# Gated cross-attention block followed by a ternary-weight quantised feed-forward layer

A Trainium2 kernel in raw Bass, and a series of changes to it. Each change is traced through the code, then its result is given.

The kernel is hand-synchronised: five engine programs run side by side, and counted semaphores such as `pnorm_ready` or `fr_ready` order every cross-engine read and write. Eight batches pass through a software pipeline in which TensorE makes projections, scores and values in PSUM banks. VectorE takes row maxima and statistics, ScalarE runs the activations, and Pool does roots, scaling and rounding. The softmax weights sit in the two halves of `prob`, are scaled in place by `rsum`, and for the middle batches (`by_blocks`) are partly transposed by VectorE's `turn_blocks`. While the last batches run, the feed-forward stage is prepared by `prep_mean`, `prep_root`, `center`, `prep_max`, `prep_scale` and `prep_quant`, linked by `fvar_ready`, `fr_ready`, `y_ready` and `fqs_ready`. Within one engine, a `Tally` counts chained steps so that each one waits for the step it reads.

## The inputs

The reference program's inputs, by name, type and shape:

~~~text
x: float32 [8, 256, 512]
ctx_2048: float32 [8, 256, 512]
g_xattn: float32 [1]
g_ffn: float32 [1]
L0_xattn_theta_w: float32 [128, 256]
L0_xattn_theta_b: float32 [128]
L0_xattn_phi_w: float32 [128, 256]
L0_xattn_phi_b: float32 [128]
L0_xattn_g_w: float32 [128, 256]
L0_xattn_g_b: float32 [128]
L0_xattn_ln_gamma: float32 [128, 512]
L0_xattn_ln_beta: float32 [128, 512]
L0_xattn_out_w: float32 [256, 128]
L0_xattn_out_b: float32 [256]
L0_ffn_w1: float32 [2048, 512]
L0_ffn_w2: float32 [2048, 512]
L0_ffn_w3: float32 [512, 2048]
~~~

## The kernel

This version passes the check below. Parts that the changes do not touch are left out, as marked.

~~~python
from contextlib import ExitStack
import concourse.bass as bass
from concourse import mybir
F32 = mybir.dt.float32
BF16 = mybir.dt.bfloat16
F32R = mybir.dt.float32r
ALU = mybir.AluOpType
ACT = mybir.ActivationFunctionType
AX_X = mybir.AxisListType.X
P = 128
ROUND = 1.5 * 2.0 ** 23
LN_EPS = 1e-5
RMS_EPS = 1e-6
QUANT_EPS = 1e-5
QMAX = 127.0
class Tally:
    def __init__(self, sem):
        self.sem, self.n = sem, 0
    def inc(self, ins):
        ins.then_inc(self.sem, 1)
        self.n += 1
    def wait(self, eng):
        eng.wait_ge(self.sem, self.n)
def gated_cross_attention_bitffn(nc, x, ctx_in, pack_a, pack_b, pack_c, w1t, w2t, w3t, out):
    B, D, T = x.shape
    L = pack_b.shape[1] // 4
    FF = w1t.shape[1]
    DH = D // P
    TC = T // P
    NT = B * DH
    NU = NT // 2
    KI = T // P
    KF = FF // P
    FC = FF // 512
    WCOLS = KI * FF
    WCH = WCOLS // 4
    WP = WCOLS // 8
    HF = FF // 2
# ... lines 39 to 44 left out
    with ExitStack() as ctx:
        def sb(name, shape, dt=F32):
            return ctx.enter_context(nc.sbuf_tensor(name, shape, dt))
        def ps(name, shape, dt=F32):
            return ctx.enter_context(nc.psum_tensor(name, shape, dt))
        def sem(name):
            return ctx.enter_context(nc.semaphore(name))
# ... lines 52 to 110 left out
        def turned_h(t):
            if t >= NT - 2:
                return (gs, probT)[t - (NT - 2)][:, :, :].rearrange("p a t -> p (a t)").bitcast(BF16)
            return hT[t % 2]
        xo = [stage[:, 4 * WP + k * T:4 * WP + (k + 1) * T] for k in range(2)]
        def result(t):
            return c_sb[:, 1, t - (NT - 2)] if t >= NT - 2 else xo[t % 2]
# ... lines 118 to 121 left out
        def b_turn(i, c):
            return banks[2] if (i, c) == (B - 1, 2) else banks[4] if i == B - 1 and c == 3 else b_pt[c % 2]
        def by_blocks(i):
            return 1 <= i <= B - 3
        def turn_no(i, c):
            return c + (2 * i + 2 if by_blocks(i) else 0 if i == 0 else 2 * (B - 3) + 4 * (i - (B - 3)))
        def in_rows(i, part):
            return part.rearrange("l (c m) -> l m c", c=TC) if by_blocks(i) else part
        def turned_p(i, c):
            if by_blocks(i) and c >= 2:
                return placed[:, :, (c - 2) * P:(c - 1) * P]
            return c_sb[:, 0, 0] if (i, c) == (B - 1, 2) else probT[:, 0] if i == B - 1 and c == 3 else probT[:, c % 2]
        def b_sc(i, c):
            return banks[(4, 5, 6, 2)[c] if i == 0 else (0, 1, 4 if by_blocks(i - 1) else 0, 2)[c]]
        b_total = banks[6]
        def b_out(i, o):
            if i < B - 2:
                return (banks[5], banks[6])[o]
            return ((banks[2], banks[6]), (banks[6], banks[2]))[i - (B - 2)][o]
        b_dn = [banks[3], banks[7]]
        b_last = [banks[7], banks[0]]
        def b_down(t):
            return banks[6] if t == NT - 2 else b_dn[t % 2]
        pair0, pair1, pair2 = (banks[0], banks[1]), (banks[2], banks[6]), (banks[4], banks[5])
        def up_banks(n):
            if n < 8:
                return (pair0, pair2, pair0, pair2, pair0, pair1, pair2, pair0)[n]
            return (pair2, pair0, pair1)[(n - 8) % 3]
        (pa_loaded, pb_loaded, gw_loaded, pc_loaded, xa_loaded, ca_loaded, ident_made, gates_ready, xvar_ready, xrstd_ready, xn_ready, cb_made,
         xc_made, proj_done, th_ready, ph_ready, g_ready, thl_ready, phl_ready, sc_done, smax_ready, exp_done, rsum_ready,
         pnorm_ready, pT_done, pT_ready, tx_done, lmean_ready, mu_done, dev_ready, var_done, txvar_ready, txrstd_ready,
         gam_done, hn_ready, z_ready, out_done, x2_ready, wabs_done, wpart_ready, wtot_done, winv_ready, wround_done,
         wq_done) = [sem(n) for n in (
            "pa_loaded", "pb_loaded", "gw_loaded", "pc_loaded", "xa_loaded", "ca_loaded", "ident_made", "gates_ready", "xvar_ready",
            "xrstd_ready", "xn_ready", "cb_made", "xc_made", "proj_done", "th_ready", "ph_ready", "g_ready", "thl_ready",
            "phl_ready", "sc_done", "smax_ready", "exp_done", "rsum_ready", "pnorm_ready", "pT_done", "pT_ready", "tx_done",
            "lmean_ready", "mu_done", "dev_ready", "var_done", "txvar_ready", "txrstd_ready", "gam_done", "hn_ready",
            "z_ready", "out_done", "x2_ready", "wabs_done", "wpart_ready", "wtot_done", "winv_ready", "wround_done",
# ... lines 160 to 176 left out
        def piece(k, p, n=1):
            at = (k % 2) * WCOLS + p * WP
            return stage[:, at:at + n * WP]
        @block.sync
        def _(sp):
            def load_x(b):
                sp.dma_start(x2[:, 2 * b * T:2 * (b + 1) * T].rearrange("p (h t) -> p h t", h=DH), x_v[b])\
                    .then_inc(x_loaded[b], 16)
            def load_c(b):
                if b >= 2:
                    sp.wait_ge(xc_made, 2 * (b - 1))
                sp.dma_start(c_sb[:, b % 2], c_v[b]).then_inc(c_loaded[b % 2], 16)
# ... lines 189 to 195 left out
            def move_blocks(i):
                sp.wait_ge(blocks_ready, 2 * i)
                sp.wait_ge(tx_done, i)
                for q in range(4):
                    for k in range(4):
                        sp.dma_start(placed[32 * k:32 * (k + 1), q], blocks[32 * q:32 * (q + 1), 2 * k * P:2 * (k + 1) * P])\
                            .then_inc(blocks_moved, 16)
# ... lines 203 to 240 left out
            def turn_x(u):
                sp.wait_ge(xq_ready, u + 1)
                if u >= 2:
                    sp.wait_ge(up2_done, 8 * (u - 1))
                sp.dma_start_transpose(xT[u % 2].rearrange("p (n r) -> p n r", r=P), xq).then_inc(xT_loaded[u % 2], 16)
# ... lines 246 to 256 left out
            def store(t):
                sp.wait_ge(xo_ready, t + 1)
                sp.dma_start(out_v[:, t:t + 1, :], result(t).rearrange("p (k t) -> p k t", k=1))\
                    .then_inc(xo_free[t % 2], 16)
# ... lines 261 to 277 left out
        def _(pool):
            G = nc.gpsimd
# ... lines 280 to 285 left out
            G.affine_select(out=ident[:, :], in_=ident[:, :], compare_op=ALU.not_equal, fill=1.0, base=0,
                            pattern=[[-1, P]], channel_multiplier=1).then_inc(ident_made, 1)
            def power(dst, src):
                return G.tensor_tensor(dst, src, neghalf[:, 0:src.shape[1]], ALU.pow)
            def x_root(i):
                pool.wait_ge(xvar_ready, 2 * i + 2)
                pool.wait_ge(xn_ready, 2 * i)
                link.inc(G.tensor_scalar(xve[:, :], xmv[:, :, 1], LN_EPS, 1.0, ALU.add, ALU.mult))
                link.wait(pool)
                power(xrs[:, :], xve[:, :]).then_inc(xrstd_ready, 1)
            def x_norm(b):
                pool.wait_ge(xrstd_ready, b + 2)
                pool.wait_ge(proj_done, 3 * b)
                for o in range(DH):
                    G.tensor_scalar(xn[:, o], x2[:, (2 * b + o) * T:(2 * b + o + 1) * T], xmv[:, o, 0:1], xrs[:, o:o + 1],
                                    ALU.subtract, ALU.mult).then_inc(xn_ready, 1)
            def x_root_first():
                for o in range(DH):
                    pool.wait_ge(xvar_ready, o + 1)
                    link.inc(G.tensor_scalar(xve[:, o:o + 1], xmv[:, o, 1:2], LN_EPS, 1.0, ALU.add, ALU.mult))
                    link.wait(pool)
                    power(xrs[:, o:o + 1], xve[:, o:o + 1]).then_inc(xrstd_ready, 1)
            def tx_root(i):
                pool.wait_ge(txvar_ready, i + 1)
                power(tsc[:, 5:6], tsc[:, 4:5]).then_inc(txrstd_ready, 1)
            def normalise(i, chunks=TC):
                pool.wait_ge(rsum_ready, i + 1)
                for c in range(2 if by_blocks(i) else chunks):
                    G.tensor_scalar(prob[:, i % 2, c], prob[:, i % 2, c], rsum[:, c:c + 1], 1.0, ALU.mult, ALU.mult)\
                        .then_inc(pnorm_ready, 1)
            def gated_context(i):
                if i < 2:
                    pool.wait_ge(gates_ready, 1)
                if i == 0:
                    pool.wait_ge(xn_ready, DH)
                pool.wait_ge(proj_done, 3 * i + 1)
                for o in range(DH):
                    at = c_sb[:, i % 2, o]
                    G.tensor_scalar(at, at, biases[:, 3 + o:4 + o], tg[:, 0:1], ALU.add, ALU.mult).then_inc(cb_made, 1)
            def weight_round(k, p):
                if p == 0:
                    pool.wait_ge(winv_ready, k + 1)
                G.tensor_scalar(piece(k, p), piece(k, p), winv[:, 0:1], ROUND, ALU.mult, ALU.add).then_inc(wround_done, 1)
            def rounds(k, lo, hi):
                for p in range(lo, hi):
                    weight_round(k, p)
            def prep_root(u):
                fmv, fsc = fmv_u[:, u % 2], fsc_u[:, u % 2]
                pool.wait_ge(fvar_ready, 2 * u + 2)
                link.inc(G.tensor_scalar(fsc[:, 0], fmv[:, :, 1], LN_EPS, 1.0, ALU.add, ALU.mult))
                link.wait(pool)
                link.inc(power(fsc[:, 1], fsc[:, 0]))
                link.wait(pool)
                link.inc(G.tensor_tensor(fsc[:, 4], fmv[:, :, 1], fsc[:, 1], ALU.mult))
                link.wait(pool)
                link.inc(G.tensor_tensor(fsc[:, 5], fsc[:, 4], fsc[:, 1], ALU.mult))
                link.wait(pool)
                link.inc(G.tensor_scalar(fsc[:, 2], fsc[:, 5], RMS_EPS, 1.0, ALU.add, ALU.mult))
                link.wait(pool)
                link.inc(power(fsc[:, 3], fsc[:, 2]))
                link.wait(pool)
                G.tensor_tensor(fsc[:, 7], fsc[:, 1], fsc[:, 3], ALU.mult).then_inc(fr_ready, 1)
            def prep_quant(u):
                y, fsc = y_sb[u % 2], fsc_u[:, u % 2]
                pool.wait_ge(fqs_ready, 2 * u + 2)
                for k in range(2):
                    link.inc(G.tensor_scalar(y[:, k], y[:, k], fsc[:, 11, k:k + 1], ROUND, ALU.mult, ALU.add))
                if u >= 1:
                    pool.wait_ge(xT_loaded[(u - 1) % 2], 16 * ((u - 1) // 2 + 1))
                link.wait(pool)
                G.tensor_scalar(xq, y[:, :, :].rearrange("p k t -> p (k t)"), -ROUND, 1.0, ALU.add, ALU.mult)\
                    .then_inc(xq_ready, 1)
# ... lines 358 to 373 left out
                pool.wait_ge(sq_done, 2 * NT + 1)
                G.tensor_scalar(hsc[:, 2:3], ssq[:, 2:3], 1.0 / FF, hsc[:, 7:8], ALU.mult, ALU.add).then_inc(hms_ready, 1)
                pool.wait_ge(hms_ready, NT)
                pool.wait_ge(qs_ready, NT - 1)
                power(hsc[:, 3:4], hsc[:, 2:3]).then_inc(hr_ready, 1)
            def quant_h(t):
                if t < 2:
                    pool.wait_ge(pT_done, turn_no(B - 2 + t, TC))
                pool.wait_ge(qs_ready, t + 1)
                h = h_sb[t % 2]
                for half in range(2):
                    part = h[:, half * HF:(half + 1) * HF]
                    link.inc(G.tensor_scalar(part, part, hsc[:, 5:6], ROUND, ALU.mult, ALU.add))
                for half in range(2):
                    lo, hi = half * HF, (half + 1) * HF
                    if t >= 2:
                        pool.wait_ge(hT_loaded[t % 2][half], 16 * (t // 2))
                    pool.wait_ge(pool_chain, link.n - 1 + half)
                    G.tensor_scalar(hq[t % 2][:, lo:hi], h[:, lo:hi], -ROUND, 1.0, ALU.add, ALU.mult).then_inc(hq_ready, 1)
            x_root_first()
            gated_context(0)
            x_root(1)
            for i in range(1, B):
                normalise(i - 1, TC - 1 if i == 1 else TC)
                gated_context(i)
                if i + 1 < B:
                    x_root(i + 1)
                if i == 7:
                    prep_quant(0)
                if 3 <= i <= 5:
                    rounds((i - 2) // 2, 4 * (i % 2), 4 * (i % 2) + 2)
                if i >= 2:
                    tx_root(i - 2)
                if i + 1 < B:
                    x_norm(i + 1)
                if i == 6:
                    prep_root(0)
                if i == 2:
                    rounds(0, 0, 4)
                elif 3 <= i <= 5:
                    rounds((i - 2) // 2, 4 * (i % 2) + 2, 4 * (i % 2) + 4)
                elif i == 7:
                    prep_root(1)
                    rounds(2, 0, 2)
            normalise(B - 1, 2)
            rounds(2, 2, 3)
            tx_root(B - 2)
            rounds(2, 3, 4)
            prep_quant(1)
            rounds(2, 4, 6)
            tx_root(B - 1)
            rounds(2, 6, 8)
            root_h(0)
            quant_h(0)
            prep_root(2)
            for t in range(2, NT):
                u = t // 2 + 1
                root_h(t - 1)
                quant_h(t - 1)
                if t % 2 == 0 and u < NU:
                    prep_quant(u)
                if t % 2 == 1 and u + 1 < NU:
                    prep_root(u + 1)
            root_last()
        @block.scalar
        def _(act):
            A = nc.scalar
# ... lines 441 to 443 left out
            def weight_abs(k, p, n=2):
                act.wait_ge(w_loaded[k % 2][p // 2], 16 * (k // 2 + 1))
                at = k * WCOLS + p * WP
                column = p // 2 if k else {3: 3, 4: 4, 6: 5}[p]
                A.activation(wq[:, at:at + n * WP], piece(k, p, n), ACT.Abs, accum_out=wsum[:, k, column:column + 1])\
                    .then_inc(wabs_done, n)
            def weight_sign(k, p, n=2):
                act.wait_ge(wround_done, 8 * k + p + n)
                at = k * WCOLS + p * WP
                A.activation(wq[:, at:at + n * WP], piece(k, p, n), ACT.Sign, bias=neground[:, 0:1]).then_inc(wq_done, n)
            M, S = weight_abs, weight_sign
            weight_work = {
                0: (None,) * 3,
                1: ((M, 0, 3, 1), None, (M, 0, 4)),
                2: ((M, 0, 6), None, (M, 1, 0)),
                3: ((M, 1, 2), (M, 1, 4), (M, 1, 6)),
                4: ((S, 0, 0), (S, 0, 2), (S, 0, 4)),
# ... lines 461 to 464 left out
            def slot(i, n):
                if weight_work[i][n] is not None:
                    step, *what = weight_work[i][n]
                    step(*what)
            def theta_high(i):
                act.wait_ge(proj_done, 3 * i + 1)
                A.activation(in_rows(i, th[:, 0]), b_th[:, :], ACT.Identity, bias=biases[:, 0:1]).then_inc(th_ready, 1)
            def phi_high(i):
                act.wait_ge(proj_done, 3 * i + 2)
                A.activation(ph[:, 0], b_ph[:, :], ACT.Identity, bias=biases[:, 1:2]).then_inc(ph_ready, 1)
            def g_copy(i):
                act.wait_ge(proj_done, 3 * i + 3)
                A.copy(gs[:, i % 2], b_g[:, :]).then_inc(g_ready, 1)
            def relu(i):
                act.wait_ge(hn_ready, i + 1)
                A.activation(hn[:, :], hn[:, :], ACT.Relu).then_inc(z_ready, 1)
            def p_copy(i, c):
                act.wait_ge(pT_done, turn_no(i, c) + 1)
                dst, src = turned_p(i, c), b_turn(i, c)[:, :]
                if by_blocks(i):
                    dst, src = dst.rearrange("s (m c) -> s c m", c=TC), src.rearrange("s (c m) -> s c m", c=TC)
                A.copy(dst, src).then_inc(pT_ready, 1)
            def exp(i, c):
                act.wait_ge(smax_ready, 4 * i + c + 1)
                A.activation(prob[:, i % 2, c], b_sc(i, c)[:, :], ACT.Exp, bias=nmax[:, c:c + 1],
                             accum_out=esum[:, c:c + 1]).then_inc(exp_done, 1)
            def normalise(i):
                act.wait_ge(rsum_ready, i + 1)
                for c in range(2 if by_blocks(i) else 2 if i else 3, TC):
                    at = prob[:, i % 2, c]
                    A.activation(at, at, ACT.Copy, scale=rsum[:, c:c + 1]).then_inc(pnorm_ready, 1)
            def center(u):
                act.wait_ge(fvar_ready, 2 * u + 2)
                if u >= 2:
                    act.wait_ge(xq_ready, u - 1)
                for k in range(2):
                    A.activation(y_sb[u % 2][:, k], x2[:, (2 * u + k) * T:(2 * u + k + 1) * T], ACT.Identity, scale=-1.0,
                                 bias=fmv_u[:, u % 2, k, 0:1]).then_inc(y_ready, 1)
            def silu(t, c):
                n, u, k = 4 * t + c, t // 2, t % 2
                if c == 0 and k == 0:
                    act.wait_ge(s12_ready, 4 * u + 4)
                if n >= 3:
                    act.wait_ge(hm_done, n - 2)
                act.wait_ge(up1_done, n + 1)
                A.activation(sil[n % 3], up_banks(n)[0][:, :], ACT.Silu, scale=s12[:, u % 2, 0, k:k + 1]).then_inc(sil_done, 1)
            def square(t, half):
                act.wait_ge(hm_done, 4 * t + 2 * half + 2)
                if half == 0 and t >= 1:
                    act.wait_ge(hms_ready, t)
                if (t, half) == (1, 1):
                    act.wait_ge(sq_done, 3)
                A.activation(junk, h_sb[t % 2][:, half * HF:(half + 1) * HF], ACT.Square,
                             accum_out=ssq[:, half:half + 1]).then_inc(sq_done, 1)
            def square_last(part):
                act.wait_ge(hm_done, 4 * (NT - 1) + 3 + part)
                lo = HF + part * 512
                A.activation(junk[:, lo - HF:lo - HF + 512], h_sb[1][:, lo:lo + 512], ACT.Square,
                             accum_out=ssq[:, 1 + part:2 + part]).then_inc(sq_done, 1)
            for i in range(B):
                theta_high(i)
                if i >= 3:
                    relu(i - 3)
                if i == 1 or by_blocks(i - 1):
                    normalise(i - 1)
                phi_high(i)
                if i == B - 1:
                    center(0)
                slot(i, 0)
                slot(i, 1)
                g_copy(i)
                if i >= 1:
                    p_copy(i - 1, 0)
                    p_copy(i - 1, 1)
                if i >= 2:
                    slot(i, 2)
                exp(i, 0)
                whole = i >= 1 and not by_blocks(i - 1)
                if whole:
                    p_copy(i - 1, 2)
                exp(i, 1)
                if i == 1:
                    slot(i, 2)
                if whole:
                    p_copy(i - 1, 3)
                exp(i, 2)
                if i == B - 1:
                    relu(B - 3)
                    center(1)
                exp(i, 3)
            normalise(B - 1)
            for c in range(TC):
                p_copy(B - 1, c)
            silu(0, 0)
            relu(B - 2)
            weight_sign(2, 0, 1)
            silu(0, 1)
            weight_sign(2, 1, 1)
            silu(0, 2)
            weight_sign(2, 2, 1)
            square(0, 0)
            silu(0, 3)
            center(2)
            silu(1, 0)
            weight_sign(2, 3, 1)
            square(0, 1)
            silu(1, 1)
            relu(B - 1)
            weight_sign(2, 4, 1)
            silu(1, 2)
            weight_sign(2, 5, 1)
            silu(1, 3)
            square(1, 0)
            weight_sign(2, 6, 1)
            silu(2, 0)
            square(1, 1)
            silu(2, 1)
            weight_sign(2, 7, 1)
            for t in range(2, NT):
# ... lines 584 to 595 left out
                if t % 2 == 1 and u < NU:
                    center(u)
            act.wait_ge(tail_a_ready, 1)
            act.wait_ge(hT_loaded[1][0], 16 * (NU - 1))
# ... lines 600 to 603 left out
        def _(dve):
            V = nc.vector
            link = Tally(dve_chain)
            def x_tile(t):
                return x2[:, t * T:(t + 1) * T]
            def x_stats(b, o):
                if b == 0:
                    dve.wait_ge((xa_loaded, x_loaded[0])[o], 16)
                    link.inc(V.bn_stats(xst[:, o], x_tile(o)))
                    link.wait(dve)
                    V.bn_aggr(xmv[:, o], xst[:, o]).then_inc(xvar_ready, 1)
                    return
                if o == 0:
                    dve.wait_ge(x_loaded[b], 16)
                link.inc(V.bn_stats(xst[:, o], x_tile(2 * b + o)))
                if o == DH - 1:
                    link.wait(dve)
                    dve.wait_ge(xn_ready, 2 * b)
                    for k in range(DH):
                        V.bn_aggr(xmv[:, k], xst[:, k]).then_inc(xvar_ready, 1)
            def x_norm(b):
                dve.wait_ge(xvar_ready, 2 * b + 2)
                if b >= 1:
                    dve.wait_ge(xrstd_ready, b + 2)
                    dve.wait_ge(proj_done, 3 * b)
                for o in range(DH):
                    if b == 0:
                        dve.wait_ge(xrstd_ready, o + 1)
                    V.tensor_scalar(xn[:, o], x_tile(2 * b + o), xmv[:, o, 0:1], xrs[:, o:o + 1], ALU.subtract, ALU.mult)\
                        .then_inc(xn_ready, 1)
            def residual(b):
                for o in range(DH):
                    if b >= 2:
                        dve.wait_ge(xn_ready, 2 * b + 2)
                    dve.wait_ge(cb_made, 2 * b + o + 1)
                    V.tensor_tensor(x_tile(2 * b + o), c_sb[:, b % 2, o], x_tile(2 * b + o), ALU.add).then_inc(xc_made, 1)
            def low_part(i, dst, bank, column, high_ready, low_ready):
                dve.wait_ge(high_ready, i + 1)
                high, low = (in_rows(i, dst[:, part]) if dst is th else dst[:, part] for part in range(2))
                V.scalar_tensor_tensor(low, bank[:, :], biases[:, column:column + 1], high, ALU.add, ALU.subtract)\
                    .then_inc(low_ready, 1)
            def row_max(i, c):
                dve.wait_ge(sc_done, 4 * i + c + 1)
                V.tensor_reduce(nmax[:, c:c + 1], b_sc(i, c)[:, :], AX_X, ALU.max, negate=True).then_inc(smax_ready, 1)
            def sum_inverse(i):
                dve.wait_ge(exp_done, 4 * i + 4)
                if i >= 1:
                    dve.wait_ge(pnorm_ready, 4 * i)
                V.reciprocal(rsum[:, :], esum[:, :]).then_inc(rsum_ready, 1)
            def turn_blocks(i, k):
                if k == 0:
                    dve.wait_ge(pnorm_ready, 4 * i + 4)
                    if i >= 2:
                        dve.wait_ge(blocks_moved, 256 * (i - 1))
                V.transpose(blocks[:, :].rearrange("p (s k r c) -> p k c s r", s=4, k=2, c=TC)[:, k],
                            prob[:, i % 2, :, (2 + k) * P:(3 + k) * P].rearrange("p c (s r) -> p c s r", r=32))\
                    .then_inc(blocks_ready, 1)
            def tx_mean(i):
                dve.wait_ge(tx_done, i + 1)
                link.inc(V.bn_stats(tst[:, :], b_tx[:, :]))
                link.wait(dve)
                link.inc(V.bn_aggr(tmv[:, :], tst[:, :]))
                link.wait(dve)
                V.tensor_scalar(tsc[:, 0:1], tmv[:, 0:1], biases[:, 2:3], None, ALU.add).then_inc(lmean_ready, 1)
            def tx_dev(i):
                dve.wait_ge(mu_done, i + 1)
                dve.wait_ge(lmean_ready, i + 1)
                link.inc(V.tensor_scalar(tsc[:, 2:3], b_st[:, 0:1], tsc[:, 0:1], None, ALU.subtract))
                link.inc(V.tensor_scalar(tsc[:, 1:2], b_st[:, 0:1], -1.0, biases[:, 2:3], ALU.mult, ALU.add))
                dve.wait_ge(dve_chain, link.n - 1)
                V.tensor_scalar(tsc[:, 3:4], tsc[:, 2:3], tsc[:, 2:3], tmv[:, 1:2], ALU.mult, ALU.add).then_inc(dev_ready, 1)
            def tx_var(i):
                dve.wait_ge(var_done, i + 1)
                V.tensor_scalar(tsc[:, 4:5], b_st[:, 1:2], LN_EPS, None, ALU.add).then_inc(txvar_ready, 1)
            def tx_gamma(i):
                if i >= 1:
                    dve.wait_ge(out_done, 2 * i)
                link.wait(dve)
                V.scalar_tensor_tensor(hn[:, :], b_tx[:, :], tsc[:, 1:2], gam[:, :], ALU.add, ALU.mult).then_inc(gam_done, 1)
            def tx_norm(i):
                dve.wait_ge(txrstd_ready, i + 1)
                dve.wait_ge(gam_done, i + 1)
                V.scalar_tensor_tensor(hn[:, :], hn[:, :], tsc[:, 5:6], bet[:, :], ALU.mult, ALU.add).then_inc(hn_ready, 1)
            def add_out(i, o):
                dve.wait_ge(out_done, 2 * i + o + 1)
                dve.wait_ge(xc_made, 2 * i + o + 1)
                V.scalar_tensor_tensor(x_tile(2 * i + o), b_out(i, o)[:, :], tg[:, 0:1], x_tile(2 * i + o), ALU.mult, ALU.add)\
                    .then_inc(x2_ready, 1)
            def weight_abs(p):
                dve.wait_ge(w_loaded[0][p // 2], 16)
                link.inc(V.tensor_reduce(wsum[:, 0, p:p + 1], piece(0, p), AX_X, ALU.add, apply_absolute_value=True))
            def weight_part(k):
                dve.wait_ge(wabs_done, 8 * k + 5)
                link.wait(dve)
                V.tensor_reduce(wpart[:, :], wsum[:, k, 0:4 if k else 6], AX_X, ALU.add).then_inc(wpart_ready, 1)
            def weight_scale(k):
                dve.wait_ge(wtot_done, k + 1)
                link.inc(V.tensor_scalar(wmt[:, :], b_total[:, 4:5], 1.0 / WCOLS, QUANT_EPS, ALU.mult, ALU.max))
                link.wait(dve)
                if k >= 1:
                    dve.wait_ge(wround_done, 8 * k)
                V.reciprocal(winv[:, :], wmt[:, :]).then_inc(winv_ready, 1)
                link.inc(V.tensor_scalar(fk[:, k:k + 1], wmt[:, :], 1.0 / QMAX, tg[:, 1:2] if k == 2 else -1.0, ALU.mult, ALU.mult))
            def row_stats(u, k):
                dve.wait_ge(x2_ready, 2 * u + k + 1)
                link.inc(V.bn_stats(fst_u[:, u % 2, k], x_tile(2 * u + k)))
            def prep_mean(u):
                link.wait(dve)
                for k in range(2):
                    V.bn_aggr(fmv_u[:, u % 2, k], fst_u[:, u % 2, k]).then_inc(fvar_ready, 1)
            def prep_max(u, k):
                dve.wait_ge(y_ready, 2 * u + 1 + k)
                link.inc(V.tensor_reduce(fsc_u[:, u % 2, 6, k:k + 1], y_sb[u % 2][:, k], AX_X, ALU.max,
                                         apply_absolute_value=True))
            def prep_scale(u):
                fsc = fsc_u[:, u % 2]
                dve.wait_ge(fr_ready, u + 1)
                link.wait(dve)
                for k in range(2):
                    link.inc(V.tensor_scalar(fsc[:, 9, k:k + 1], fsc[:, 6, k:k + 1], fsc[:, 7, k:k + 1], QUANT_EPS,
                                             ALU.mult, ALU.max))
                link.wait(dve)
                link.inc(V.reciprocal(fsc[:, 10], fsc[:, 9]))
                link.wait(dve)
                for k in range(2):
                    V.tensor_scalar(fsc[:, 11, k:k + 1], fsc[:, 10, k:k + 1], QMAX, fsc[:, 7, k:k + 1], ALU.mult, ALU.mult)\
                        .then_inc(fqs_ready, 1)
                for w in range(2):
                    for k in range(2):
                        V.tensor_scalar(s12[:, u % 2, w, k:k + 1], fsc[:, 9, k:k + 1], fk[:, w:w + 1], None, ALU.mult)\
                            .then_inc(s12_ready, 1)
            def hmul(t, c):
# ... lines 736 to 744 left out
            def absmax(t, half):
                dve.wait_ge(hm_done, 4 * t + 2 * half + 2)
                link.inc(V.tensor_reduce(m2[:, half:half + 1], h_sb[t % 2][:, half * HF:(half + 1) * HF], AX_X, ALU.max,
                                         apply_absolute_value=True))
            def absmax_last(part):
# ... lines 750 to 754 left out
                if part == 0:
                    link.inc(V.tensor_scalar(hsc[:, 8:9], m2[:, 0:1], m2[:, 1:2], None, ALU.max))
                else:
                    link.inc(V.tensor_scalar(hsc[:, 0:1], m2[:, 2:3], hsc[:, 8:9], None, ALU.max))
            def hidden_max(t):
                link.wait(dve)
                link.inc(V.tensor_scalar(hsc[:, 0:1], m2[:, 0:1], m2[:, 1:2], None, ALU.max))
            def hidden_scale(t):
                dve.wait_ge(hr_ready, t + 1)
# ... lines 764 to 766 left out
                link.inc(V.reciprocal(hsc[:, 6:7], hsc[:, 4:5]))
                link.inc(V.tensor_scalar(dq[:, t % 4:t % 4 + 1], hsc[:, 4:5], fk[:, 2:3], None, ALU.mult))
                dve.wait_ge(dve_chain, link.n - 1)
                V.scalar_tensor_tensor(hsc[:, 5:6], hsc[:, 6:7], QMAX, hsc[:, 3:4], ALU.mult, ALU.mult).then_inc(qs_ready, 1)
            def down(t):
                dve.wait_ge(dn_done, t + 1)
                if 2 <= t < NT - 2:
                    dve.wait_ge(xo_free[t % 2], 16 * (t // 2))
                V.scalar_tensor_tensor(result(t), b_down(t)[:, :], dq[:, t % 4:t % 4 + 1], x_tile(t), ALU.mult, ALU.add)\
                    .then_inc(xo_ready, 1)
            def first_steps(i):
                if i == 1:
                    sum_inverse(0)
                x_stats(i + 1, 0)
                low_part(i, th, b_th, 0, th_ready, thl_ready)
                if i == 0:
                    low_part(0, ph, b_ph, 1, ph_ready, phl_ready)
                x_stats(i + 1, 1)
                if i == 1:
                    low_part(1, ph, b_ph, 1, ph_ready, phl_ready)
                    weight_abs(0)
                row_max(i, 0)
# ... lines 789 to 801 left out
            def third_step():
                dve.wait_ge(gates_ready, 1)
                dve.wait_ge(pc_loaded, 16)
                sum_inverse(1)
                tx_mean(0)
                x_stats(3, 0)
                low_part(2, th, b_th, 0, th_ready, thl_ready)
                turn_blocks(1, 0)
                turn_blocks(1, 1)
                low_part(2, ph, b_ph, 1, ph_ready, phl_ready)
                x_stats(3, 1)
                tx_dev(0)
                tx_gamma(0)
                weight_part(0)
                row_max(2, 0)
                tx_var(0)
                residual(2)
                row_max(2, 1)
                weight_scale(0)
                tx_norm(0)
                row_max(2, 2)
                row_max(2, 3)
            def later_step(i):
                weight = {4: 1, 7: 2}.get(i)
                sum_inverse(i - 1)
                if i + 1 < B:
                    x_stats(i + 1, 0)
                low_part(i, th, b_th, 0, th_ready, thl_ready)
                if by_blocks(i - 1):
                    turn_blocks(i - 1, 0)
                    turn_blocks(i - 1, 1)
                low_part(i, ph, b_ph, 1, ph_ready, phl_ready)
                if weight is not None:
                    weight_scale(weight)
                tx_mean(i - 2)
                add_out(i - 3, 0)
                if i == 7:
                    prep_max(0, 0)
                    prep_max(0, 1)
                    prep_scale(0)
                if i + 1 < B:
                    x_stats(i + 1, 1)
                tx_dev(i - 2)
                tx_gamma(i - 2)
                add_out(i - 3, 1)
                if i == 4:
                    row_stats(0, 0)
                elif i == 5:
                    row_stats(0, 1)
                    prep_mean(0)
                elif i == 6:
                    row_stats(1, 0)
                elif i == 7:
                    row_stats(1, 1)
                    prep_mean(1)
                row_max(i, 0)
                tx_var(i - 2)
                residual(i)
                row_max(i, 1)
                tx_norm(i - 2)
                row_max(i, 2)
                row_max(i, 3)
                if i in (3, 6):
                    weight_part({3: 1, 6: 2}[i])
            for o in range(DH):
                x_stats(0, o)
            x_norm(0)
            for i in range(B):
                if i < 2:
                    first_steps(i)
                elif i == 2:
                    third_step()
                else:
                    later_step(i)
            sum_inverse(B - 1)
            tx_mean(B - 2)
            add_out(B - 3, 0)
            tx_dev(B - 2)
            tx_gamma(B - 2)
            add_out(B - 3, 1)
            tx_var(B - 2)
            prep_max(1, 0)
            prep_max(1, 1)
            tx_norm(B - 2)
            prep_scale(1)
            hmul(0, 0)
            tx_mean(B - 1)
            row_stats(2, 0)
            row_stats(2, 1)
            prep_mean(2)
            hmul(0, 1)
            add_out(B - 2, 0)
            tx_dev(B - 1)
            hmul(0, 2)
            add_out(B - 2, 1)
            tx_gamma(B - 1)
            tx_var(B - 1)
            absmax(0, 0)
# ... lines 900 to 905 left out
            hidden_scale(0)
            prep_max(2, 0)
            hmul(1, 2)
            prep_max(2, 1)
            absmax(1, 0)
            hmul(1, 3)
            add_out(B - 1, 0)
            add_out(B - 1, 1)
            absmax(1, 1)
            hidden_max(1)
            for t in range(2, NT):
# ... lines 917 to 924 left out
                if t == 2:
                    prep_scale(2)
                if odd:
                    prep_mean(t // 2 + 2)
                if even:
                    prep_max(t // 2 + 1, 0)
                    prep_max(t // 2 + 1, 1)
                hmul(t, 2)
                if 3 <= t < NT - 1:
                    down(t - 3)
                if even:
                    prep_scale(t // 2 + 1)
                if t == NT - 1:
                    absmax_last(0)
# ... lines 939 to 961 left out
        def _(pe):
            mm, tr = nc.tensor.matmul, nc.tensor.transpose
            def theta(i):
                if i == 0:
                    pe.wait_ge(pa_loaded, 16)
                elif i == 1:
                    pe.wait_ge(thl_ready, 1)
                else:
                    pe.wait_ge(exp_done, 4 * i - 3 if by_blocks(i - 2) else 4 * i - 1)
                if i >= 1:
                    pe.wait_ge(c_loaded[i % 2], 16 * (i // 2 + 1))
# ... lines 973 to 977 left out
            def phi(i):
                if i == 0:
                    pe.wait_ge(pb_loaded, 16)
                elif i == 1:
                    pe.wait_ge(phl_ready, 1)
                elif by_blocks(i - 2):
                    pe.wait_ge(exp_done, 4 * i - 2)
                for h in range(DH):
                    if i == 0 or h == 0:
                        pe.wait_ge(xn_ready, h + 1 if i == 0 else 2 * i + 2)
                    last = mm(b_ph[:, :], phi_w[:, h], xn[:, h], start=h == 0, stop=h == DH - 1)
                last.then_inc(proj_done, 1)
            def g(i):
                if i == 0:
                    pe.wait_ge(gw_loaded, 16)
                else:
                    pe.wait_ge(exp_done, 4 * i)
                for c in range(TC):
                    for h in range(DH):
                        last = mm(b_g[:, c * P:(c + 1) * P], xn[:, h, c * P:(c + 1) * P], g_w[:, h],
                                  start=h == 0, stop=h == DH - 1)
                last.then_inc(proj_done, 1)
            def scores(i, c):
                if c == 0:
                    pe.wait_ge(thl_ready, i + 1)
                    pe.wait_ge(phl_ready, i + 1)
                elif c == 2 and i >= 1 and not by_blocks(i - 1):
                    pe.wait_ge(exp_done, 4 * i + 1)
                elif c == 3:
                    pe.wait_ge(g_ready, i + 1)
                for n, (a, b) in enumerate(((0, 0), (0, 1), (1, 0))):
                    last = mm(b_sc(i, c)[:, :], th[:, a, c * P:(c + 1) * P], ph[:, b], start=n == 0, stop=n == 2)
                last.then_inc(sc_done, 1)
            def turn_p(i, c):
# ... lines 1012 to 1015 left out
                if (i, c) == (B - 1, 2):
                    pe.wait_ge(exp_done, 4 * B)
                elif turn_no(i, c) >= 2:
                    pe.wait_ge(pT_ready, turn_no(i, c) - 1 if (i, c) != (B - 1, 3) else turn_no(i, 1))
                if c == 1 and i >= 2:
                    pe.wait_ge(x2_ready, 2 * (i - 2) + 1)
                for tc in range(TC):
                    last = tr(b_turn(i, c)[:, tc * P:(tc + 1) * P], prob[:, i % 2, tc, c * P:(c + 1) * P], ident[:, :])
                last.then_inc(pT_done, 1)
            def values(i, c):
                if by_blocks(i) and c >= 2:
                    pe.wait_ge(blocks_moved, 256 * i)
                else:
                    pe.wait_ge(pT_ready, turn_no(i, c) + 1)
                if c == 0 and i >= 1:
                    pe.wait_ge(gam_done, i)
                last = mm(b_tx[:, :], gs[:, i % 2, c * P:(c + 1) * P], turned_p(i, c), start=c == 0, stop=c == TC - 1)
                if c == TC - 1:
                    last.then_inc(tx_done, 1)
            def out_proj(i, o):
# ... lines 1036 to 1048 left out
            def mean_mm(i):
                pe.wait_ge(lmean_ready, i + 1)
                if i >= 1:
                    pe.wait_ge(txvar_ready, i)
                mm(b_st[:, 0:1], avg[:, :], tsc[:, 0:1], start=True, stop=True).then_inc(mu_done, 1)
            def var_mm(i):
                pe.wait_ge(dev_ready, i + 1)
                mm(b_st[:, 1:2], avg[:, :], tsc[:, 3:4], start=True, stop=True).then_inc(var_done, 1)
            def weight_total(k, i):
                pe.wait_ge(wpart_ready, k + 1)
                if i >= 4:
                    pe.wait_ge(x2_ready, 2 * (i - 3))
                mm(b_total[:, 4:5], avg[:, :], wpart[:, :], start=True, stop=True).then_inc(wtot_done, 1)
            def up(t, c):
# ... lines 1063 to 1066 left out
                elif n == 1:
                    pe.wait_ge(pT_ready, turn_no(B - 1, TC))
                elif n == 5:
                    pe.wait_ge(exp_done, 4 * B)
# ... lines 1071 to 1193 left out
def kernel(**inputs):
# ... lines 1195 to 1198 left out
    def by_row(w):
        return np.transpose(np.asarray(w).reshape(P, -1, P), (2, 1, 0)).reshape(P, -1)
# ... lines 1201 to 1213 left out
    args = [nc.dram_tensor(f"{name}_dram", a.shape, mybir.dt.from_np(a.dtype), kind="ExternalInput").ap()
            for name, a in arrays.items()]
    out = nc.dram_tensor("out_dram", arrays["x"].shape, F32, kind="ExternalOutput").ap()
# ... lines 1217 to 1220 left out
~~~

## The check

Each version is built for the chip and then run in the instruction-level simulator with its race detector on. The run must end, and the outputs must be finite and agree with the reference within bounds. A version can fail by a data race (a PSUM bank conflict among them), a semaphore race, a deadlock, NaN or inf, wrong values, a read of memory that it has not written, or a refusal by the build. The simulator fills memory that was never written with NaN and refuses most reads of bytes that still belong to an earlier tile.

## Change 1, to the kernel above

~~~diff
--- before.py
+++ after.py
@@ -310,7 +310,7 @@
                 power(tsc[:, 5:6], tsc[:, 4:5]).then_inc(txrstd_ready, 1)
             def normalise(i, chunks=TC):
                 pool.wait_ge(rsum_ready, i + 1)
-                for c in range(2 if by_blocks(i) else chunks):
+                for c in range(4 if by_blocks(i) else chunks):
                     G.tensor_scalar(prob[:, i % 2, c], prob[:, i % 2, c], rsum[:, c:c + 1], 1.0, ALU.mult, ALU.mult)\
                         .then_inc(pnorm_ready, 1)
             def gated_context(i):
@@ -398,7 +398,9 @@
                 gated_context(i)
                 if i + 1 < B:
                     x_root(i + 1)
-                if i == 7:
+                if i == 6:
+                    prep_root(0)
+                elif i == 7:
                     prep_quant(0)
                 if 3 <= i <= 5:
                     rounds((i - 2) // 2, 4 * (i % 2), 4 * (i % 2) + 2)
@@ -406,8 +408,6 @@
                     tx_root(i - 2)
                 if i + 1 < B:
                     x_norm(i + 1)
-                if i == 6:
-                    prep_root(0)
                 if i == 2:
                     rounds(0, 0, 4)
                 elif 3 <= i <= 5:
@@ -490,7 +490,7 @@
                              accum_out=esum[:, c:c + 1]).then_inc(exp_done, 1)
             def normalise(i):
                 act.wait_ge(rsum_ready, i + 1)
-                for c in range(2 if by_blocks(i) else 2 if i else 3, TC):
+                for c in range(4 if by_blocks(i) else 2 if i else 3, TC):
                     at = prob[:, i % 2, c]
                     A.activation(at, at, ACT.Copy, scale=rsum[:, c:c + 1]).then_inc(pnorm_ready, 1)
             def center(u):
@@ -528,8 +528,6 @@
                 if i == 1 or by_blocks(i - 1):
                     normalise(i - 1)
                 phi_high(i)
-                if i == B - 1:
-                    center(0)
                 slot(i, 0)
                 slot(i, 1)
                 g_copy(i)
@@ -552,6 +550,8 @@
                     relu(B - 3)
                     center(1)
                 exp(i, 3)
+                if i == B - 2:
+                    center(0)
             normalise(B - 1)
             for c in range(TC):
                 p_copy(B - 1, c)
@@ -826,6 +826,9 @@
                 sum_inverse(i - 1)
                 if i + 1 < B:
                     x_stats(i + 1, 0)
+                else:
+                    prep_max(0, 0)
+                    prep_max(0, 1)
                 low_part(i, th, b_th, 0, th_ready, thl_ready)
                 if by_blocks(i - 1):
                     turn_blocks(i - 1, 0)
@@ -835,12 +838,10 @@
                     weight_scale(weight)
                 tx_mean(i - 2)
                 add_out(i - 3, 0)
-                if i == 7:
-                    prep_max(0, 0)
-                    prep_max(0, 1)
-                    prep_scale(0)
                 if i + 1 < B:
                     x_stats(i + 1, 1)
+                else:
+                    prep_scale(0)
                 tx_dev(i - 2)
                 tx_gamma(i - 2)
                 add_out(i - 3, 1)
~~~

The change gives all four chunks of each by_blocks batch to Pool's normalise, leaving none to ScalarE's, and runs prep_root(0), center(0) and prep_max(0) earlier; prep_scale(0) moves to another line but keeps its place in VectorE's order. Two things are to be checked: whether every wait of the moved fvar_ready, y_ready, fr_ready and fqs_ready chain is met without a cycle among the engines, and whether each chunk of prob is scaled once before turn_p and turn_blocks read it.

VectorE's step 5 follows `row_stats(0, 1)` with `prep_mean(0)`, which raises fvar_ready to 2. Pool's iteration 6 opens with normalise(5), fed by sum_inverse(5) in step 6, so prep_root(0) finds its 2 and raises fr_ready to 1. center(0) follows exp(6, 3), waits only for fvar_ready, and raises y_ready to 2. No printed line touches y_sb[0] before it. In step 7 prep_max(0, 0) and (0, 1) wait for y_ready 1 and 2, and prep_scale(0) for fr_ready 1. It stands behind add_out(4, 0), whose Pool input tx_root(4) belongs to iteration 6. Its fqs_ready 2 then frees prep_quant(0) in iteration 7. No producer needs its own consumer.

TC is 4. For batches 1 to 5 Pool's range(4) scales chunks 0 to 3 and ScalarE's range(4, TC) is empty, so each chunk is scaled once. pnorm_ready reaches `4 * i + 4`, turn_blocks' count, only with all four done, and sum_inverse(i + 1) waits for the same count before it overwrites rsum. turn_p reads the same four chunks; its wait on them is among the lines left out, and the change keeps four increments per batch. Pool's normalise(i - 1) precedes x_root(i + 1), so turn_blocks never waits on a line behind VectorE's own x_stats.

Verdict: it passes the check.

Result: the version passed the check.

## Change 2, on top of change 1

~~~diff
--- before.py
+++ after.py
@@ -310,7 +310,7 @@
                 power(tsc[:, 5:6], tsc[:, 4:5]).then_inc(txrstd_ready, 1)
             def normalise(i, chunks=TC):
                 pool.wait_ge(rsum_ready, i + 1)
-                for c in range(4 if by_blocks(i) else chunks):
+                for c in range(2 if by_blocks(i) else chunks):
                     G.tensor_scalar(prob[:, i % 2, c], prob[:, i % 2, c], rsum[:, c:c + 1], 1.0, ALU.mult, ALU.mult)\
                         .then_inc(pnorm_ready, 1)
             def gated_context(i):
@@ -408,6 +408,8 @@
                     tx_root(i - 2)
                 if i + 1 < B:
                     x_norm(i + 1)
+                if i == 6:
+                    prep_root(0)
                 if i == 2:
                     rounds(0, 0, 4)
                 elif 3 <= i <= 5:
@@ -855,6 +857,21 @@
                 elif i == 7:
                     row_stats(1, 1)
                     prep_mean(1)
+                if by_blocks(i - 1):
+                    turn_blocks(i - 1, 0)
+                    turn_blocks(i - 1, 1)
+                low_part(i, ph, b_ph, 1, ph_ready, phl_ready)
+                if weight is not None:
+                    weight_scale(weight)
+                tx_mean(i - 2)
+                add_out(i - 3, 0)
+                if i == 7:
+                    prep_max(0, 0)
+                    prep_max(0, 1)
+                    prep_scale(0)
+                tx_dev(i - 2)
+                tx_gamma(i - 2)
+                add_out(i - 3, 1)
                 row_max(i, 0)
                 tx_var(i - 2)
                 residual(i)
~~~

The change limits Pool's normalise to two chunks for by_blocks batches, adds a prep_root(0) call after x_norm, and adds a run of turn_blocks, low_part and other calls to later_step. Two things are to be checked: whether pnorm_ready reaches the four increments per batch that turn_blocks awaits, and whether phl_ready, blocks_ready and fr_ready still match the counts their waiters expect.

ScalarE's normalise keeps range(4, TC) for a by_blocks batch, which is empty with TC at 4, and Pool's loop is now range(2). Batch 0 gives three increments on Pool and one on ScalarE, so pnorm_ready is 4. normalise(1) brings it to 6, and no line gives batch 1 more. VectorE's third_step calls `turn_blocks(1, 0)`, which waits for 8. Pool, past gated_context(2), is at x_root(3), waiting for xvar_ready 8 with 6 given by batches 0 to 2. The missing two come from `x_stats(3, 1)`, behind turn_blocks in third_step, while Pool's normalise(2) sits behind x_root(3). The circle is closed.

The second place holds faults too. From later_step(3), phl_ready rises twice per step and blocks_ready, through step 6, four times, so scores(4, 0) finds its 5 and move_blocks(3) its 6 already in step 3. Two calls of prep_root(0) put fr_ready at 2, the count that prep_scale(1) awaits. All of these lie behind step 2, so the missing increments stop the run first.

Verdict: it deadlocks.

Result: the version deadlocked.

~~~text
DeadlockException: Deadlock detected!
simulate(): machine quiescent with 11 timeline(s) still parked — deadlock:
  Core 0: DVE waits for PL, PL waits for DVE.
  Core 0: DVE is stuck at I-1557 (StreamTranspose, kernel.py:660): pnorm_ready (Sem123) is 6 and must be >= 8. PL I-386 (TensorScalarPtr, kernel.py:314) would add 1, but comes 11 instructions after I-370, where PL is stuck; 15 more instructions would add to it.
  Core 0: PL is stuck at I-370 (EventSemaphore, just before kernel.py:293): xvar_ready (Sem108) is 6 and must be >= 8. DVE I-1564 (BNStatsAggregate, kernel.py:625) would add 1, but comes 5 instructions after I-1557, where DVE is stuck; 9 more instructions would add to it.
[cut]
~~~

## Change 3, on top of change 1

~~~diff
--- before.py
+++ after.py
@@ -310,7 +310,7 @@
                 power(tsc[:, 5:6], tsc[:, 4:5]).then_inc(txrstd_ready, 1)
             def normalise(i, chunks=TC):
                 pool.wait_ge(rsum_ready, i + 1)
-                for c in range(4 if by_blocks(i) else chunks):
+                for c in range(2 if by_blocks(i) else chunks):
                     G.tensor_scalar(prob[:, i % 2, c], prob[:, i % 2, c], rsum[:, c:c + 1], 1.0, ALU.mult, ALU.mult)\
                         .then_inc(pnorm_ready, 1)
             def gated_context(i):
@@ -490,7 +490,7 @@
                              accum_out=esum[:, c:c + 1]).then_inc(exp_done, 1)
             def normalise(i):
                 act.wait_ge(rsum_ready, i + 1)
-                for c in range(4 if by_blocks(i) else 2 if i else 3, TC):
+                for c in range(2 if by_blocks(i) else 2 if i else 3, TC):
                     at = prob[:, i % 2, c]
                     A.activation(at, at, ACT.Copy, scale=rsum[:, c:c + 1]).then_inc(pnorm_ready, 1)
             def center(u):
~~~

The change splits the scaling of by_blocks batches between the engines, with chunks 0 and 1 in Pool's normalise and the remaining chunks in ScalarE's. Two things are to be checked: whether the two ranges together scale each chunk of prob once and raise pnorm_ready four times per batch, and whether ScalarE's wait on rsum_ready before phi_high can always be met.

For batches 1 to 5 Pool's range(2) takes chunks 0 and 1 and ScalarE's range(2, TC), with TC at 4, takes 2 and 3. Batch 0 has three chunks on Pool and ScalarE's range(3, TC). Batch 6 has four on Pool, and ScalarE's test `by_blocks(i - 1)` is false for it. Batch 7 has two on each. Every chunk is scaled once and pnorm_ready rises by four per batch, so turn_blocks' `4 * i + 4` means all chunks are done. sum_inverse(i) waits for `4 * i` before it overwrites rsum, so both engines have finished reading the previous batch's values.

In iteration i ScalarE's normalise(i - 1) waits for rsum_ready i. sum_inverse(i - 1) stands in VectorE's step i before both low_part calls, the first users of iteration i's theta_high and phi_high. It waits for exp_done 4 * i, whose last increment is exp(i - 1, 3) one ScalarE iteration earlier, and for pnorm_ready 4 * (i - 1), raised in iteration i - 1 on Pool and ScalarE. Neither count needs phi_high(i), so the wait is met.

Verdict: it passes the check.

Result: the version passed the check.
